# A change to a kernel

A Trainium2 kernel in raw Bass. Each change is traced through the code before it is run; then its result is given, and at the end why.

## The inputs

The reference program's inputs, by name, type and shape:

~~~text
L0_attn_x: float32 [1, 2048, 128]
L0_attn_wq: float32 [128, 128]
L0_attn_wk: float32 [128, 128]
L0_attn_wv: float32 [128, 128]
L0_attn_wo: float32 [128, 128]
L0_attn_w1: float32 [128, 352]
L0_attn_w2: float32 [352, 128]
L0_attn_w3: float32 [128, 352]
L0_attn_ln1_g: float32 [128]
L0_attn_ln1_b: float32 [128]
L0_attn_ln2_g: float32 [128]
L0_attn_ln2_b: float32 [128]
L0_ffn_gate_W: float32 [128, 8]
L0_ffn_mlp_W1: float32 [4, 128, 512]
L0_ffn_mlp_b1: float32 [4, 512]
L0_ffn_mlp_W2: float32 [4, 512, 128]
L0_ffn_mlp_b2: float32 [4, 128]
L0_ffn_kan_ln_g0: float32 [4, 128]
L0_ffn_kan_ln_b0: float32 [4, 128]
L0_ffn_kan_sl_W0: float32 [4, 1024, 256]
L0_ffn_kan_sl_b0: float32 [4, 256]
L0_ffn_kan_ln_g1: float32 [4, 256]
L0_ffn_kan_ln_b1: float32 [4, 256]
L0_ffn_kan_sl_W1: float32 [4, 2048, 128]
L0_ffn_kan_sl_b1: float32 [4, 128]
~~~

## The kernel

This version passes the check below. Parts that the changes do not touch are left out, as marked.

~~~python
from contextlib import ExitStack
import numpy as np
import concourse.bass as bass
from concourse import mybir
ALU = mybir.AluOpType
ACT = mybir.ActivationFunctionType
AX = mybir.AxisListType
F32 = mybir.dt.float32
BF16 = mybir.dt.bfloat16
F16 = mybir.dt.float16
I32 = mybir.dt.int32
U32 = mybir.dt.uint32
P = 128
T = 2048
NT = T // P
C = 128
NE = 8
# ... lines 18 to 41 left out
    sb, sem = k.sb, k.sem
# ... lines 43 to 78 left out
    sb = k.sb
# ... lines 80 to 96 left out
def moe_weights(nc, k, ctx, n):
    sb = lambda name, shape: ctx.enter_context(nc.sbuf_tensor(f"{name}_{n}", shape, F32))
# ... lines 99 to 119 left out
    q.dma_start(k.kan_w1[:, e], a.kan_sl_W1[e].rearrange("(c p g) o -> p c g o", p=P, g=G)
                ).then_inc(k.kan_loaded[n][e], 16)
N_MLP = E2 + 3
EARLY = 1
FOLDS = (G.bit_length() - 1) + ((F2C * G).bit_length() - 1)
def route(nc, k, a, n):
# ... lines 126 to 132 stand in the diff
        st = sb("st", [P, NT, 6])
        mv = sb("mv", [P, NT, 2])
        var_eps = sb("var_eps", [P, NT])
        var_eps2 = sb("var_eps2", [P, NT])
        rstd = sb("rstd", [P, NT])
        rstd2 = sb("rstd2", [P, NT])
# ... lines 139 to 142 left out
        prob = sb("prob", [P, NT, NE])
# ... lines 144 to 158 left out
        at = sb("at", [P, TOPK, NT])
# ... lines 160 to 192 left out
        with nc.Block() as block:
            @block.vector
            def _(dve):
# ... lines 196 to 213 left out
                for t in range(NT):
                    last = nc.vector.tensor_scalar(xn[:, t], k.xs[:, t], mv[:, t, 0:1], rstd[:, t:t + 1],
                                                   ALU.subtract, ALU.mult)
# ... lines 217 to 223 left out
                nc.vector.tensor_tensor(below[:], logit[:], bc(top[:], 2, NE),
                                        ALU.subtract).then_inc(below_ready, 1)
# ... lines 226 to 249 left out
                link(nc.vector.tensor_tensor(base[:], blocks_up_to[:], blocks[:], ALU.subtract))
# ... lines 251 to 253 left out
                link(nc.vector.tensor_tensor(up_to[:], up_to[:], tile_sum[:], ALU.subtract))
# ... lines 255 to 302 left out
                link(nc.vector.tensor_tensor(weighed[:], prob[:], chosen[:], ALU.mult))
                nc.vector.tensor_tensor(tmp[:], pick[:], bc(prob[:], 1, TOPK), ALU.mult)
# ... lines 305 to 318 left out
            def _(sp):
                if n == 0:
                    sp.dma_start(k.xs[:], a.x[0].rearrange("(t p) c -> p t c", p=P)).then_inc(k.x_loaded, 16)
                    load_shared(sp, k, a)
                load_mlps(sp, k, a, n)
                load_kan(sp, k, a, n, 0)
                rows = k.x_rows.rearrange("(h t p) c -> h p t c", h=2, p=P)
                sp.wait_ge(xn_ready, NT)
                sp.dma_start(rows[0], xn[:]).then_inc(k.rows_in_dram[n], 16)
                load_kan(sp, k, a, n, 1)
                sp.wait_ge(xh_ready, NT)
                sp.dma_start(rows[1], xh[:]).then_inc(k.rows_in_dram[n], 16)
                load_kan(sp, k, a, n, 2)
                load_kan(sp, k, a, n, 3)
                sp.wait_ge(k.rows_in_dram[n], 32)
            @block.gpsimd
            def _(pool):
                if n == 0:
                    make_constants(pool, k)
                    pool.wait_ge(k.const_made, k.N_CONST)
                pool.wait_ge(var_ready, 1)
                nc.gpsimd.tensor_tensor(rstd[:], var_eps[:], k.minus_half[:], ALU.pow).then_inc(rstd_ready, 1)
                pool.wait_ge(var_ready, 2)
                nc.gpsimd.tensor_tensor(rstd2[:], var_eps2[:], k.minus_half[:], ALU.pow).then_inc(rstd_ready, 1)
                if n == 0:
                    pool.wait_ge(k.kan_loaded[0][E2 - 1], 16 * 2)
                    by_rows = k.kan_w1[:, E2 - 1].rearrange("p c g o -> p (c g) o")
                    done = 0
                    for src, dst, rows in ((k.kan_w0[:, E2 - 1], fold0, G), (by_rows, fold1, F2C * G)):
                        while rows > 1:
                            rows //= 2
                            nc.gpsimd.tensor_tensor(dst[:, 0:rows], src[:, 0:rows], src[:, rows:2 * rows],
                                                    ALU.add).then_inc(folded, 1)
                            done += 1
                            pool.wait_ge(folded, done)
                            src = dst
                    assert done == FOLDS
# ... lines 356 to 407 left out
            def _(act):
                for g in range(NT // 4):
                    act.wait_ge(xT_ready, g + 1)
                    nc.scalar.copy(xnT[:, g * 4 * P:(g + 1) * 4 * P], xT_ps[g % 2][:]).then_inc(xT_copied, 1)
                act.wait_ge(rstd_ready, 2)
                for t in range(NT):
                    nc.scalar.activation(xh[:, t], xn[:, t], ACT.Copy, scale=rstd2[:, t:t + 1]).then_inc(xh_ready, 1)
                act.wait_ge(below_ready, 1)
                nc.scalar.activation(prob[:], below[:], ACT.Exp).then_inc(prob_ready, 1)
def load_experts(nc, eng, row):
    return nc.values_load_multi_w_load_instructions(
        row, engines=[eng.engine], min_val=0, max_val=E2 - 1,
        skip_runtime_bounds_check_because="the table counts the experts that end before a block, E2 - 1 at most")[1]
def mlp_blocks(nc, k, a, n):
# ... lines 422 to 428 stand in the diff
        hT = sb("m_hT", [P, FC, P])
        y = [sb(f"m_y{u}", [P, C]) for u in range(2)]
        rows_now = [sb(f"m_rows_now{u}", [P, 2], I32) for u in range(2)]
        xT_ps = ps("m_xT_ps", [P, P])
# ... lines 433 to 439 stand in the diff
        cleared, noted, rows_ready = sem("m_cleared"), sem("m_noted"), sem("m_rows_ready")
        def pairs(eng):
            return eng.value_load(k.n_pairs[0:1, 0:1], min_val=1, max_val=(MAXB + 2) // 2)
        def experts(eng, ii):
            return load_experts(nc, eng, k.experts[0:1, 0, bass.ds(ii, 1)])
        with nc.Block() as block:
            @block.gpsimd
            def _(pool):
                end = pairs(pool)
                def gather(u, rows):
                    pool.indirect_dma_start(
                        x_in[u][:], None, k.x_rows,
                        bass.IndirectOffsetOnAxis(ap=rows.bitcast(U32), axis=0)).then_inc(loaded[u], 16)
                def one_round(i, ii, u, first):
                    pool.wait_ge(turned, i + 2)
                    if not first:
                        pool.wait_ge(stored[u], ii * 16)
# ... lines 457 to 464 left out
                    pool.indirect_dma_start(
                        k.y_rows, bass.IndirectOffsetOnAxis(ap=rows_now[u][:, 1:2].bitcast(U32), axis=0),
                        y[u][:], None).then_inc(stored[u], 16)
# ... lines 468 to 476 left out
                for u in range(2):
                    pool.wait_ge(loaded[u], end * 16 + (32 - 16 * u))
                    pool.wait_ge(stored[u], end * 16)
                    pool.sem_inc(noted, 1)
            @block.tensor
            def _(pe):
                end = pairs(pe)
                def turn(u, nth):
                    pe.wait_ge(loaded[u], nth * 16)
# ... lines 486 to 513 left out
            def _(dve):
                end = pairs(dve)
                nc.vector.memset(hT[:], 0.0).then_inc(cleared, 1)
                dve.wait_ge(turned, 1)
                nc.vector.tensor_copy(xT[:], xT_ps[:]).then_inc(xT_ready, 1)
                with dve.Fori(0, end) as ii:
                    e_pair = experts(dve, ii)
                    for u in range(2):
                        i = 2 * ii + u
                        e_last, e = e_pair[u], e_pair[u + 1]
                        dve.wait_ge(z_done, i + 1)
                        nc.vector.tensor_tensor(z[:], z_ps[:], k.mlp_b1[:, bass.ds(e, 1)],
                                                ALU.add).then_inc(z_ready, 1)
                        dve.wait_ge(turned, i + 2)
                        nc.vector.tensor_copy(xT[:], xT_ps[:]).then_inc(xT_ready, 1)
                        dve.wait_ge(y_done, i + 1)
                        dve.wait_ge(y_free, i + 1)
                        nc.vector.tensor_tensor(y[u][:], y_ps[:], k.mlp_b2[:, bass.ds(e_last, 1)],
                                                ALU.add).then_inc(y_ready, 1)
            @block.scalar
            def _(act):
                end = pairs(act)
                act.wait_ge(cleared, 1)
                act.preload_act_table(ACT.Gelu)
                act.sem_inc(hT_ready, 1)
                with act.Fori(0, end) as ii:
                    for u in range(2):
                        act.wait_ge(zT_done, 2 * ii + u + 1)
                        nc.scalar.activation(hT[:], zT_ps[:], ACT.Gelu).then_inc(hT_ready, 1)
def kan_blocks(nc, k, a, n):
# ... lines 544 to 550 stand in the diff
        basis0 = sb("k_basis0", [P, G, P])
        z = sb("k_z", [P, F2])
        st = sb("k_st", [P, 6])
        mv = sb("k_mv", [P, 2])
        var_eps = sb("k_var_eps", [P, 1])
        rstd = sb("k_rstd", [P, 1])
        zn = sb("k_zn", [P, F2])
        h1T = sb("k_h1T", [P, F2C, P])
        tanh1 = sb("k_tanh1", [P, G, F2C, P])
        basis1 = sb("k_basis1", [P, G, F2C, P])
        y = [sb(f"k_y{u}", [P, C]) for u in range(2)]
        rows_now = [sb(f"k_rows_now{u}", [P, 2], I32) for u in range(2)]
        rows_first = sb("k_rows_first", [P, LEAD - 1, 2], I32)
        xT_ps = ps("k_xT_ps", [P, P])
# ... lines 565 to 571 stand in the diff
        z_done, z_ready, stats_done, var_ready = sem("k_z_done"), sem("k_z_ready"), sem("k_stats_done"), sem("k_var_ready")
        mean_ready, rstd_ready, zn_ready = sem("k_mean_ready"), sem("k_rstd_ready"), sem("k_zn_ready")
        znT_done, h1_ready = sem("k_znT_done"), sem("k_h1_ready")
        y_done, y_ready, y_free = sem("k_y_done"), sem("k_y_ready"), sem("k_y_free")
        noted, rows_ready = sem("k_noted"), sem("k_rows_ready")
        H0, H1 = 2, 4
        G0, G1 = G // H0, G // H1
# ... lines 579 to 582 left out
        with nc.Block() as block:
            @block.gpsimd
            def _(pool):
# ... lines 586 to 590 left out
                def gather(u, rows):
                    pool.indirect_dma_start(
                        x_in[u][:], None, k.x_rows,
                        bass.IndirectOffsetOnAxis(ap=rows.bitcast(U32), axis=0)).then_inc(loaded[u], 16)
                def one_round(i, ii, u, first):
                    pool.wait_ge(turned, i + 2)
                    if not first:
                        pool.wait_ge(stored[u], ii * 16)
# ... lines 599 to 609 left out
                    pool.indirect_dma_start(
                        k.y_rows, bass.IndirectOffsetOnAxis(ap=rows_now[u][:, 1:2].bitcast(U32), axis=0),
                        y[u][:], None).then_inc(stored[u], 16)
# ... lines 613 to 623 left out
                for u in range(2):
                    pool.wait_ge(loaded[u], end * 16 + (32 - 16 * u))
                    pool.wait_ge(stored[u], end * 16)
                    pool.sem_inc(noted, 1)
            @block.tensor
            def _(pe):
                end = pairs(pe)
                def turn(u, nth):
                    pe.wait_ge(loaded[u], nth * 16)
# ... lines 633 to 669 left out
            def _(dve):
# ... lines 671 to 684 left out
                with dve.Fori(0, end) as ii:
                    e_pair = experts(dve, ii)
                    for u in range(2):
# ... lines 688 to 691 left out
                        for h in range(H1):
                            if h == H1 - 1:
                                dve.wait_ge(z_done, i + 1)
                                nc.vector.tensor_tensor(z[:], k.kan_b0[:, bass.ds(e, 1)], z_ps[:],
                                                        ALU.subtract).then_inc(z_ready, 1)
# ... lines 697 to 709 left out
                        nc.vector.tensor_scalar(zn[:], z[:], mv[:, 0:1], rstd[:], ALU.subtract,
# ... lines 711 to 720 left out
                        nc.vector.tensor_tensor(y[u][:], k.kan_b1[:, bass.ds(e_last, 1)], y_ps[:],
                                                ALU.subtract).then_inc(y_ready, 1)
# ... lines 723 to 740 left out
                            if g % G1 == G1 - 1:
                                ins.then_inc(tanh1_done, 1)
                        act.wait_ge(h0_ready, i + 2)
                        act.wait_ge(basis0_ready, H0 * i + H0)
                        tanh0_parts()
def combine(nc, k, a, n, out):
# ... lines 747 to 754 stand in the diff
            @block.scalar
            def _(act):
                for g, part in enumerate(parts):
                    act.dma_start(got[:, 1, part], rows[:, 1, part]).then_inc(loaded[g], 16)
            @block.vector
            def _(dve):
                for g in range(NT // PART):
                    dve.wait_ge(loaded[g], 16 * TOPK)
                    for j in range(TOPK):
                        for t in range(g * PART, (g + 1) * PART):
                            last = nc.vector.scalar_tensor_tensor(k.xs[:, t], got[:, j, t], k.weight[:, j, t:t + 1],
                                                                  k.xs[:, t], ALU.mult, ALU.add)
                        if j == 0:
                            last.then_inc(first_added, 1)
                            dve.wait_ge(first_added, g + 1)
                    last.then_inc(x_ready, 1)
            @block.sync
            def _(sp):
                for g, part in enumerate(parts):
                    sp.dma_start(got[:, 0, part], rows[:, 0, part]).then_inc(loaded[g], 16)
                if out is not None:
                    tiles = out[0].rearrange("(t p) c -> p t c", p=P)
                    for g, part in enumerate(parts):
                        sp.wait_ge(x_ready, g + 1)
                        sp.dma_start(tiles[:, part], k.xs[:, part]).then_inc(k.stored_out, 16)
                    sp.wait_ge(k.stored_out, 16 * (NT // PART))
def moe(nc, k, a, n, out=None):
    with ExitStack() as ctx:
        moe_weights(nc, k, ctx, n)
        route(nc, k, a, n)
        mlp_blocks(nc, k, a, n)
        kan_blocks(nc, k, a, n)
        combine(nc, k, a, n, out)
NH = 16
# ... lines 789 to 804 left out
    link(last)
    for t in range(NT):
        last = dve.bn_aggr(mv[:, t], st[:, t])
    link(last)
    dve.tensor_scalar(var_eps[:], mv[:, :, 1], EPS, None, ALU.add).then_inc(ready, 1)
def project(nc, k, a, s):
# ... lines 811 to 817 stand in the diff
        n1T = sb("n1T", [P, T])
        w = sb("w", [P, 3, C])
        wp = sb("wp", [P, 4, C])
        cos = sb("cos", [P, T])
        sin = sb("sin", [P, T])
        st = sb("st", [P, NT, 6])
        mv = sb("mv", [P, NT, 2])
        rstd_sq = sb("rstd_sq", [P, NT])
        scale = sb("scale", [P, NT])
        var_eps = sb("var_eps", [P, NT])
        rstd = sb("rstd", [P, 2, NT])
        part = sb("part", [P, 2, PARTS, 2 * W4], BF16)
        by_cos = sb("by_cos", [P, W4])
        by_sin = sb("by_sin", [P, W4])
# ... lines 832 to 838 stand in the diff
        loaded, w_swapped, var_ready, rstd_ready = sem("loaded"), sem("w_swapped"), sem("var_ready"), sem("rstd_ready")
        n1_ready, nT_done, nT_ready = sem("n1_ready"), sem("nT_done"), sem("nT_ready")
        qk_done, qk_used, v_done, v_used = sem("qk_done"), sem("qk_used"), sem("v_done"), sem("v_used")
        rot_ready, hi_ready, rest_ready, mid_ready = sem("rot_ready"), sem("hi_ready"), sem("rest_ready"), sem("mid_ready")
        parts_ready, k_cleared, q_cleared = sem("parts_ready"), sem("k_cleared"), sem("q_cleared")
# ... lines 844 to 850 stand in the diff
        def key_rows(r0, r1, odd):
            return s.k_stack[r0:r1].bitcast(F32).rearrange("r (p two) t -> r two p t", two=2)[:, odd]
        def half(g):
            return slice((g % 2) * W4, (g % 2 + 1) * W4)
        def load_stack(q, odd, h, x, loaded_by_q):
            cols = slice(2 * h * W4, 2 * (h + 1) * W4)
# ... lines 857 to 868 left out
        with nc.Block() as block:
            @block.sync
            def _(sp):
                sp.dma_start(w[:, 0], a.wq).then_inc(loaded, 16)
                sp.dma_start(w[:, 1], a.wk).then_inc(loaded, 16)
                sp.dma_start(w[:, 2], a.wv).then_inc(loaded, 16)
                sp.dma_start(k.ln_vec[:], a.attn_ln).then_inc(loaded, 16)
                sp.dma_start(cos[:], a.cos).then_inc(loaded, 16)
                sp.dma_start(sin[:], a.sin).then_inc(loaded, 16)
# ... lines 878 to 882 left out
                def store_parts(h, x):
                    cols = slice(2 * h * W4, 2 * (h + 1) * W4)
# ... lines 885 to 929 left out
            def _(dve):
# ... lines 931 to 935 left out
                nc.vector.tensor_copy(s.ident16[:], k.ident[:]).then_inc(s.ident16_ready, 1)
# ... lines 937 to 941 left out
                for t in range(NT):
                    nc.vector.tensor_scalar(s.res[:, t], k.xs[:, t], mv[:, t, 0:1], rstd[:, 0, t:t + 1],
                                            ALU.subtract, ALU.mult)
                dve.wait_ge(rstd_ready, 2)
                link(nc.vector.tensor_tensor(scale[:], rstd[:, 0], rstd[:, 1], ALU.mult))
                for t in range(NT):
                    nc.vector.tensor_scalar(n1[:, t], k.xs[:, t], mv[:, t, 0:1], scale[:, t:t + 1],
                                            ALU.subtract, ALU.mult).then_inc(n1_ready, 1)
                dve.wait_ge(loaded, 16 * 6)
# ... lines 951 to 959 left out
                def values(g):
                    dst = s.v_parts[:, g * 4 + 1:(g + 1) * 4 + 1]
                    by_head = lambda x: x.rearrange("p (t h d) -> p t h d", t=4, h=NH)
                    dve.wait_ge(v_done, g + 1)
                    v = v_ps[:].rearrange("p t (h d) -> p t h d", h=NH)
                    link(nc.vector.tensor_copy(dst[:, :, :, 0:HD], v))
                    nc.vector.tensor_tensor(by_head(vrest[:]), v, dst[:, :, :, 0:HD], ALU.subtract).then_inc(v_used, 1)
                    dve.wait_ge(v_used, g + 1)
                    link(nc.vector.tensor_copy(dst[:, :, :, HD:2 * HD], by_head(vrest[:])))
                    link(nc.vector.tensor_tensor(dst[:, :, :, 2 * HD:3 * HD], by_head(vrest[:]),
                                                 dst[:, :, :, HD:2 * HD], ALU.subtract))
                def last_part(u):
                    x, g = 1 - u % 2, u // 2
                    dve.wait_ge(mid_ready, u + 1)
                    nc.vector.tensor_tensor(part[:, x, 2, half(g)], rest[:], part[:, x, 1, half(g)],
                                            ALU.subtract).then_inc(parts_ready, 1)
                for u in range(NU):
                    x, g = 1 - u % 2, u // 2
                    cols = slice(g * W4, (g + 1) * W4)
# ... lines 979 to 985 left out
                    if u % 2 == 0:
                        values(g)
# ... lines 988 to 991 left out
                    nc.vector.tensor_tensor(rest[:], turned_[:], part[:, x, 0, half(g)],
                                            ALU.subtract).then_inc(rest_ready, 1)
                last_part(NU - 1)
            @block.scalar
            def _(act):
                def chunk_T(g):
                    act.wait_ge(nT_done, g + 1)
                    nc.scalar.activation(n1T[:, g * W4:(g + 1) * W4], nT_ps[:], ACT.Identity,
# ... lines 1000 to 1006 left out
                act.wait_ge(loaded, 16 * 6)
# ... lines 1008 to 1019 left out
            def _(pe):
# ... lines 1021 to 1029 left out
                for u in range(NU):
# ... lines 1031 to 1039 left out
                                                    start=True, stop=True)
                        last.then_inc(v_done, 1)
                    if u >= 2:
                        pe.wait_ge(qk_used, u - 1)
                    nc.tensor.matmul(q_ps[x][0][:], wp[:, x], n1T[:, g * W4:(g + 1) * W4], start=True, stop=True)
                    nc.tensor.matmul(q_ps[x][1][:], wp[:, 2 + x], n1T[:, g * W4:(g + 1) * W4], start=True,
                                     stop=True).then_inc(qk_done, 1)
# ... lines 1047 to 1053 stand in the diff
        mpart = sb("mpart", [NH, PARTS, T], BF16)
        NG = NH // QK_G
        scored, reduced = sem("scored"), sem("reduced")
        mT_done, mT_ready = sem("mT_done"), sem("mT_ready")
        hi, rest1, mid, low, out_done, in_done = (sem("hi"), sem("rest1"), sem("mid"), sem("low"), sem("out_done"),
                                                 sem("in_done"))
        m_dram = nc.dram_tensor("m_parts", [PARTS, NH, T], BF16, kind="Internal").ap()
        with ExitStack() as psctx:
            sc_ps = [psctx.enter_context(nc.psum_tensor(f"x_sc_ps{g}", [P, QK_G, 2 * P], F32)) for g in range(NG)]
            with nc.Block() as block:
                @block.tensor
                def _(pe):
                    pe.wait_ge(s.mask_set, 3)
                    pe.wait_ge(s.ident16_ready, 1)
                    def scores(i, first):
                        keys = P if first else 2 * P
                        for g in range(NG):
                            if not first:
                                pe.wait_ge(reduced, i * NG + g - NG + 1)
                            for b in range(QK_G // 2):
                                h = g * QK_G + 2 * b
                                bank = sc_ps[g][:, 2 * b:2 * b + 2, 2 * P - keys:]
                                nc.tensor.matmul(bank, s.ident16[:], s.mask[:, :, 2 * P - keys:],
                                                 start=True, stop=False)
                                for j in range(2):
                                    q = s.q_stack[:, h // 2, bass.ds(i * P, P)]
                                    kk = s.k_stack[:, h + j, bass.ds(i * P - (keys - P), keys)]
                                    last = nc.tensor.matmul(bank[:, j], q, kk, start=False, stop=(j == 1))
                            last.then_inc(scored, 1)
                    scores(0, True)
                    with pe.Fori(1, NT) as i:
                        scores(i, False)
                @block.vector
                def _(dve):
                    def reduce(i, first):
                        for g in range(NG):
                            dve.wait_ge(scored, i * NG + g + 1)
                            src = sc_ps[g][:, :, P:] if first else sc_ps[g][:]
                            dst = minus_max[:, bass.ds(i, 1), g * QK_G:(g + 1) * QK_G]
                            nc.vector.tensor_reduce(dst, src, AX.X, ALU.max, negate=True).then_inc(reduced, 1)
# ... lines 1094 to 1099 stand in the diff
            def _(pe):
                for t in range(NT):
                    last = nc.tensor.transpose(mT_ps[t // 4][:, (t % 4) * P:(t % 4 + 1) * P], minus_max[:, t],
                                               k.ident[:])
                    if t % 4 == 3:
                        last.then_inc(mT_done, 1)
            @block.vector
            def _(dve):
                for g in range(NT // 4):
                    dve.wait_ge(mT_done, g + 1)
                    last = nc.vector.tensor_copy(mT[:, g * 4 * P:(g + 1) * 4 * P], mT_ps[g][:])
                last.then_inc(mT_ready, 1)
                dve.wait_ge(mT_ready, 1)
                nc.vector.tensor_copy(mpart[:, 0], mT[:]).then_inc(hi, 1)
                dve.wait_ge(hi, 1)
                nc.vector.tensor_tensor(mrest[:], mT[:], mpart[:, 0], ALU.subtract).then_inc(rest1, 1)
                dve.wait_ge(rest1, 1)
                nc.vector.tensor_copy(mpart[:, 1], mrest[:]).then_inc(mid, 1)
                dve.wait_ge(mid, 1)
                nc.vector.tensor_tensor(mpart[:, 2], mrest[:], mpart[:, 1], ALU.subtract).then_inc(low, 1)
            @block.sync
            def _(sp):
                sp.wait_ge(low, 1)
                sp.dma_start(m_dram.rearrange("r h t -> h r t"), mpart[:]).then_inc(out_done, 16)
                sp.wait_ge(out_done, 16)
                for odd in range(2):
                    row = 64 * odd + M_ROW
                    sp.dma_start(s.q_stack[row:row + PARTS, :, 0:T],
                                 m_dram.rearrange("r (p two) t -> two r p t", two=2)[odd]).then_inc(in_done, 16)
                sp.wait_ge(in_done, 32)
def attend(nc, k, a, s):
# ... lines 1131 to 1137 stand in the diff
        prob = [prob_bufs[0], prob_bufs[1], prob_bufs[2], prob_bufs[1]]
        hi = [sb(f"hi{u}", [P, NH, 2 * P], F16) for u in range(2)]
        low = [sb(f"low{u}", [P, NH, 2 * P], F16) for u in range(2)]
        total = sb("total", [P, NH, HD])
        inv = sb("inv", [P, NH])
        sc_ps = [ps(f"sc_ps{g}", [P, QK_G, 2 * P]) for g in range(2)]
        o_ps = [ps(f"o_ps{u}", [P, NH, VW]) for u in range(2)]
        scored, exp_done, out_done = sem("scored"), sem("exp_done"), sem("out_done")
        hi_act, hi_dve = sem("hi_act"), sem("hi_dve")
        low_pool, low_dve = sem("low_pool"), sem("low_dve")
        total_ready, inv_ready, att_ready = sem("total_ready"), sem("inv_ready"), sem("att_ready")
        cleared = sem("cleared")
        def head_slice(g):
            return slice(g * QK_G, (g + 1) * QK_G)
        def all_rounds(eng, one_round):
            for j in range(2):
                one_round(j, j, first=(j == 0), second=(j == 1))
            with eng.Fori(1, NT // 2) as jj:
                for u in range(2):
                    one_round(2 * jj + u, u, first=False, second=False)
        with nc.Block() as block:
# ... lines 1159 to 1168 stand in the diff
                        for m, (p_, tile) in enumerate(terms):
                            last = nc.tensor.matmul(o_ps[u][:, h], p_, s.v_parts[:, bass.ds(tile, 1), h],
                                                    start=(m == 0), stop=(m == 3))
                    last.then_inc(out_done, 1)
                def one_round(j, u, first, second):
                    for g in range(NG):
                        if g >= 2 or not first:
# ... lines 1176 to 1185 left out
                        if not first:
                            if g == 0 and not second:
                                pe.wait_ge(att_ready, j - 1)
                            values(j - 1, 1 - u, g)
                pe.wait_ge(cleared, 2)
                pe.sem_inc(att_ready, 1)
                all_rounds(pe, one_round)
                pe.wait_ge(att_ready, NT - 1)
                for g in range(NG):
                    values(NT - 1, 1, g)
            @block.scalar
            def _(act):
# ... lines 1198 to 1208 stand in the diff
                    if not first:
                        act.wait_ge(out_done, j * NG + g - 3)
                    nc.scalar.copy(hi[u][:, head_slice(g)], prob[g][:]).then_inc(hi_act, 1)
                def one_round(j, u, first, second):
                    exp(j, 0, first)
# ... lines 1214 to 1229 stand in the diff
                def round_off(j, u, g, first):
                    dve.wait_ge(exp_done, j * NG + g + 1)
                    if not first:
# ... lines 1233 to 1242 stand in the diff
                    dve.wait_ge(out_done, j * NG + NG)
                    sums = o_ps[u][:, :, 0:PARTS * HD].rearrange("p h (r d) -> p h d r", r=PARTS)
                    nc.vector.tensor_reduce(total[:], sums, AX.X, ALU.add).then_inc(total_ready, 1)
                    nc.vector.reciprocal(inv[:], o_ps[u][:, :, PARTS * HD]).then_inc(inv_ready, 1)
                    dve.wait_ge(total_ready, j + 1)
                    dve.wait_ge(inv_ready, j + 1)
                    nc.vector.tensor_tensor(
                        s.att[:, bass.ds(j, 1)].rearrange("p t (h d) -> p (t h) d", h=NH), total[:],
                        bc(inv[:], 2, HD), ALU.mult).then_inc(att_ready, 1)
# ... lines 1252 to 1260 stand in the diff
                nc.vector.memset(low[1][:].bitcast(F32), 0.0).then_inc(cleared, 1)
                all_rounds(dve, one_round)
                normalize(NT - 2, 0)
                dve.wait_ge(att_ready, NT)
                normalize(NT - 1, 1)
def finish_attention(nc, k, a, s):
# ... lines 1267 to 1273 stand in the diff
        st = sb("st", [P, NT, 6])
        mv = sb("mv", [P, NT, 2])
        var_eps = sb("var_eps", [P, NT])
        rstd = sb("rstd", [P, NT])
        n2 = [sb(f"n2{u}", [P, 4, C]) for u in range(2)]
        n2T = [sb(f"n2T{u}", [P, W4]) for u in range(2)]
        gate = sb("gate", [P, 3, W4])
        hid = [sb(f"hid{u}", [P, 3, W4]) for u in range(2)]
        T_ps = [ps(f"T_ps{u}", [P, W4]) for u in range(2)]
        w_ps = [ps(f"w_ps{u}", [P, 4, C]) for u in range(2)]
        u1_ps = [ps(f"u1_ps{x}", [P, W4]) for x in range(2)]
        u3_ps = [ps(f"u3_ps{x}", [P, W4]) for x in range(2)]
# ... lines 1286 to 1290 left out
        y_done, h_added, x_ready = sem("y_done"), sem("h_added"), sem("x_ready")
        def chunk(g):
            return slice(4 * g, 4 * g + 4)
        with nc.Block() as block:
            @block.tensor
            def _(pe):
# ... lines 1297 to 1330 left out
                def by_w2(g):
# ... lines 1332 to 1334 left out
                    else:
                        pe.wait_ge(x_ready, g - 1)
# ... lines 1337 to 1380 left out
            def _(pool):
                for g in range(NCH):
                    pool.wait_ge(var_ready, g + 1)
                    nc.gpsimd.tensor_tensor(rstd[:, chunk(g)], var_eps[:, chunk(g)], k.minus_half[:, chunk(g)],
                                            ALU.pow).then_inc(rstd_ready, 1)
            @block.vector
            def _(dve):
                def normalize(g):
# ... lines 1389 to 1391 left out
                    for t in range(4):
                        at = 4 * g + t
                        last = nc.vector.tensor_scalar(n2[g % 2][:, t], s.res[:, at], mv[:, at, 0:1],
                                                       rstd[:, at:at + 1], ALU.subtract, ALU.mult)
# ... lines 1396 to 1417 left out
                def add_ffn(g):
                    dve.wait_ge(y_done, g + 1)
                    nc.vector.tensor_tensor(k.xs[:, chunk(g)], k.xs[:, chunk(g)], w_ps[g % 2][:],
                                            ALU.add).then_inc(x_ready, 1)
# ... lines 1422 to 1433 left out
def attention(nc, k, a):
    with ExitStack() as ctx:
        sb = lambda name, shape, dt=F32: ctx.enter_context(nc.sbuf_tensor(f"s_{name}", shape, dt))
        s = Names()
        s.res = sb("res", [P, NT, C])
        s.wo = sb("wo", [P, C])
        s.w1 = sb("w1", [P, HID])
        s.w3 = sb("w3", [P, HID])
# ... lines 1442 to 1448 stand in the diff
            s.q_stack = sb2("q_stack", [P, PAIRS, T + P], BF16)
            s.k_stack = sb2("k_stack", [P, NH, T], BF16)
            s.v_parts = sb2("v_parts", [P, NT + 1, NH, VW], BF16)
            s.mask = sb2("mask", [P, 2, 2 * P], BF16)
            s.ident16 = sb2("ident16", [P, P], BF16)
            project(nc, k, a, s)
            maxima(nc, k, a, s)
# ... lines 1456 to 1491 stand in the diff
        "L0_ffn_kan_ln_b0", "L0_ffn_kan_sl_W0", "L0_ffn_kan_sl_b0", "L0_ffn_kan_ln_g1", "L0_ffn_kan_ln_b1",
        "L0_ffn_kan_sl_W1", "L0_ffn_kan_sl_b1"]
def kernel(**inputs):
    import concourse.bacc as bacc
    from concourse.bass_utils import run_bass_kernel_spmd
    nc = bacc.Bacc("TRN2", target_bir_lowering=False, num_devices=1)
# ... lines 1498 to 1521 left out
~~~

## The check

Each version is built for the chip and then run in the instruction-level simulator with its race detector on. The run must end, and the outputs must be finite and agree with the reference within bounds. A version can fail by a data race, a semaphore race, a deadlock, NaN or inf, wrong values, a read of memory that it has not written, or a refusal by the build. The simulator fills memory that was never written with NaN and refuses most reads of bytes that still belong to an earlier tile.

## Change 1, to the kernel above

~~~diff
--- before.py
+++ after.py
@@ -126,7 +126,7 @@
     with ExitStack() as ctx:
         sb = lambda name, shape, dt=F32: ctx.enter_context(nc.sbuf_tensor(f"{name}_{n}", shape, dt))
         ps = lambda name, shape: ctx.enter_context(nc.psum_tensor(f"{name}_{n}", shape, F32))
-        sem = lambda name: k.phase_sem(f"{name}_{n}")
+        sem = lambda name: k.moe_sem(name)
         xn = sb("xn", [P, NT, C])
         xnT = sb("xnT", [P, NT * P])
         xh = sb("xh", [P, NT, C])
@@ -422,7 +422,7 @@
     with ExitStack() as ctx:
         sb = lambda name, shape, dt=F32: ctx.enter_context(nc.sbuf_tensor(f"{name}_{n}", shape, dt))
         ps = lambda name, shape: ctx.enter_context(nc.psum_tensor(f"{name}_{n}", shape, F32))
-        sem = lambda name: k.phase_sem(f"{name}_{n}")
+        sem = lambda name: k.moe_sem(name)
         x_in = [sb(f"m_x_in{u}", [P, C]) for u in range(2)]
         xT = sb("m_xT", [P, P])
         z = sb("m_z", [P, F])
@@ -433,7 +433,7 @@
         z_ps = ps("m_z_ps", [P, F])
         zT_ps = ps("m_zT_ps", [P, FC, P])
         y_ps = ps("m_y_ps", [P, C])
-        loaded, stored = ([sem(f"m_{x}{u}") for u in range(2)] for x in ("loaded", "stored"))
+        loaded, stored = ([k.sem(f"m_{x}{u}_{n}") for u in range(2)] for x in ("loaded", "stored"))
         turned, xT_ready = sem("m_turned"), sem("m_xT_ready")
         z_done, z_ready, zT_done = sem("m_z_done"), sem("m_z_ready"), sem("m_zT_done")
         hT_ready, y_done, y_ready, y_free = sem("m_hT_ready"), sem("m_y_done"), sem("m_y_ready"), sem("m_y_free")
@@ -544,7 +544,7 @@
     with ExitStack() as ctx:
         sb = lambda name, shape, dt=F32: ctx.enter_context(nc.sbuf_tensor(f"{name}_{n}", shape, dt))
         ps = lambda name, shape: ctx.enter_context(nc.psum_tensor(f"{name}_{n}", shape, F32))
-        sem = lambda name: k.phase_sem(f"{name}_{n}")
+        sem = lambda name: k.moe_sem(name)
         x_in = [sb(f"k_x_in{u}", [P, C]) for u in range(2)]
         h0T = sb("k_h0T", [P, P])
         tanh0 = sb("k_tanh0", [P, G, P])
@@ -565,7 +565,7 @@
         z_ps = ps("k_z_ps", [P, F2])
         znT_ps = ps("k_znT_ps", [P, F2C, P])
         y_ps = ps("k_y_ps", [P, C])
-        loaded, stored = ([sem(f"k_{x}{u}") for u in range(2)] for x in ("loaded", "stored"))
+        loaded, stored = ([k.sem(f"k_{x}{u}_{n}") for u in range(2)] for x in ("loaded", "stored"))
         turned, h0_ready = sem("k_turned"), sem("k_h0_ready")
         tanh0_done, basis0_ready = sem("k_tanh0_done"), sem("k_basis0_ready")
         tanh1_done, basis1_ready = sem("k_tanh1_done"), sem("k_basis1_ready")
@@ -747,8 +747,8 @@
     PART = 4
     with ExitStack() as ctx:
         got = ctx.enter_context(nc.sbuf_tensor(f"got_{n}", [P, TOPK, NT, C], F32))
-        loaded = [k.phase_sem(f"got_loaded{g}_{n}") for g in range(NT // PART)]
-        first_added, x_ready = (k.phase_sem(f"{x}_{n}") for x in ("first_added", "x_ready"))
+        loaded = [k.moe_sem(f"got_loaded{g}") for g in range(NT // PART)]
+        first_added, x_ready = (k.moe_sem(x) for x in ("first_added", "x_ready"))
         rows = k.y_rows[0:TOPK * T].rearrange("(j t p) c -> p j t c", j=TOPK, p=P)
         parts = [slice(g * PART, (g + 1) * PART) for g in range(NT // PART)]
         with nc.Block() as block:
@@ -811,7 +811,7 @@
     with ExitStack() as ctx:
         sb = lambda name, shape, dt=F32: ctx.enter_context(nc.sbuf_tensor(f"a_{name}", shape, dt))
         ps = lambda name, shape: ctx.enter_context(nc.psum_tensor(f"a_{name}", shape, F32))
-        sem = lambda name: k.phase_sem(f"a_{name}")
+        sem = lambda name: k.sem(f"a_{name}")
         W4 = 4 * P
         NCH = NT // 4
         n1 = sb("n1", [P, NT, C])
@@ -832,7 +832,6 @@
         turned_ = sb("turned", [P, W4])
         rest = sb("rest", [P, W4])
         vrest = sb("vrest", [P, W4])
-        vrest2 = sb("vrest2", [P, W4])
         nT_ps = ps("nT_ps", [P, W4])
         q_ps = [[ps(f"q_ps{x}{y}", [P, W4]) for y in range(2)] for x in range(2)]
         v_ps = ps("v_ps", [P, 4, C])
@@ -844,7 +843,6 @@
         parts_out = [sem(f"parts_out{x}") for x in range(2)]
         v_set, k_ones = sem("v_set"), sem("k_ones")
         stacked = [sem("stacked"), k.sem("stacked_by_pool")]
-        v_hi, v_rest, v_mid, v_rest2, v_split = sem("v_hi"), sem("v_rest"), sem("v_mid"), sem("v_rest2"), sem("v_split")
         step = sem("step")
         parts_dram = nc.dram_tensor("qk_parts", [2, 2, PARTS, HD * PAIRS, T], BF16, kind="Internal").ap()
         NU = 2 * NCH
@@ -1047,7 +1045,7 @@
 def maxima(nc, k, a, s):
     with ExitStack() as ctx:
         sb = lambda name, shape, dt=F32: ctx.enter_context(nc.sbuf_tensor(f"x_{name}", shape, dt))
-        sem = lambda name: k.phase_sem(f"x_{name}")
+        sem = lambda name: k.sem(f"x_{name}")
         minus_max = sb("minus_max", [P, NT, NH])
         mT = sb("mT", [NH, T])
         mrest = sb("mrest", [NH, T])
@@ -1094,6 +1092,10 @@
                     reduce(0, True)
                     with dve.Fori(1, NT) as i:
                         reduce(i, False)
+                @block.gpsimd
+                def _(pool):
+                    for used in k.moe_sems.values():
+                        pool.sem_clear(used)
         mT_ps = [ctx.enter_context(nc.psum_tensor(f"x_mT_ps{g}", [NH, 4 * P], F32)) for g in range(NT // 4)]
         with nc.Block() as block:
             @block.tensor
@@ -1131,7 +1133,7 @@
     with ExitStack() as ctx:
         sb = lambda name, shape, dt=F32: ctx.enter_context(nc.sbuf_tensor(f"p_{name}", shape, dt))
         ps = lambda name, shape: ctx.enter_context(nc.psum_tensor(f"p_{name}", shape, F32))
-        sem = lambda name: k.phase_sem(f"p_{name}")
+        sem = lambda name: k.sem(f"p_{name}")
         NG = NH // QK_G
         assert NG == 4
         prob_bufs = [sb(f"prob{g}", [P, QK_G, 2 * P]) for g in range(3)]
@@ -1159,10 +1161,7 @@
             @block.tensor
             def _(pe):
                 def values(j, u, g):
-                    if g == 0:
-                        pe.wait_ge(low_pool, j + 1)
-                    else:
-                        pe.wait_ge(low_dve, j * 3 + g)
+                    pe.wait_ge(low_dve if g % 2 else low_pool, j * 2 + g // 2 + 1)
                     for h in range(g * QK_G, (g + 1) * QK_G):
                         terms = [(x[w_][:, h, c * P:(c + 1) * P], tile)
                                  for w_, c, tile in ((1 - u, 1, j), (u, 0, j + 1)) for x in (hi, low)]
@@ -1198,11 +1197,13 @@
                 def exp(j, g, first):
                     act.wait_ge(scored, j * NG + g + 1)
                     if g == 0 and not first:
-                        act.wait_ge(low_pool, j)
+                        act.wait_ge(low_pool, j * 2 - 1)
                     if g == 1 and not first:
-                        act.wait_ge(low_dve, j * 3)
+                        act.wait_ge(low_dve, j * 2)
+                    if g == 2 and not first:
+                        act.wait_ge(low_pool, j * 2)
                     if g == 3:
-                        act.wait_ge(low_dve, j * 3 + 1)
+                        act.wait_ge(low_dve, j * 2 + 1)
                     nc.scalar.activation(prob[g][:], sc_ps[g % 2][:], ACT.Exp).then_inc(exp_done, 1)
                 def round_off(j, u, g, first):
                     act.wait_ge(exp_done, j * NG + g + 1)
@@ -1214,16 +1215,19 @@
                     exp(j, 1, first)
                     round_off(j, u, 0, first)
                     exp(j, 2, first)
-                    round_off(j, u, 2, first)
                     exp(j, 3, first)
                 act.preload_act_table(ACT.Exp)
                 all_rounds(act, one_round)
             @block.gpsimd
             def _(pool):
                 def one_round(j, u, first, second):
-                    pool.wait_ge(hi_act, j * 2 + 1)
-                    nc.gpsimd.tensor_tensor(low[u][:, head_slice(0)], prob[0][:], hi[u][:, head_slice(0)],
-                                            ALU.subtract).then_inc(low_pool, 1)
+                    for g in (0, 2):
+                        if g == 0:
+                            pool.wait_ge(hi_act, j + 1)
+                        else:
+                            pool.wait_ge(hi_dve, j * 3 + 2)
+                        nc.gpsimd.tensor_tensor(low[u][:, head_slice(g)], prob[g][:], hi[u][:, head_slice(g)],
+                                                ALU.subtract).then_inc(low_pool, 1)
                 all_rounds(pool, one_round)
             @block.vector
             def _(dve):
@@ -1233,10 +1237,7 @@
                         dve.wait_ge(out_done, j * NG + g - 3)
                     nc.vector.tensor_copy(hi[u][:, head_slice(g)], prob[g][:]).then_inc(hi_dve, 1)
                 def remainder(j, u, g):
-                    if g == 2:
-                        dve.wait_ge(hi_act, j * 2 + 2)
-                    else:
-                        dve.wait_ge(hi_dve, j * 2 + (g + 1) // 2)
+                    dve.wait_ge(hi_dve, j * 3 + g)
                     nc.vector.tensor_tensor(low[u][:, head_slice(g)], prob[g][:], hi[u][:, head_slice(g)],
                                             ALU.subtract).then_inc(low_dve, 1)
                 def normalize(j, u):
@@ -1252,9 +1253,9 @@
                 def one_round(j, u, first, second):
                     round_off(j, u, 1, first)
                     remainder(j, u, 1)
+                    round_off(j, u, 2, first)
                     if not first and not second:
                         normalize(j - 2, u)
-                    remainder(j, u, 2)
                     round_off(j, u, 3, first)
                     remainder(j, u, 3)
                 nc.vector.memset(hi[1][:].bitcast(F32), 0.0).then_inc(cleared, 1)
@@ -1267,7 +1268,7 @@
     with ExitStack() as ctx:
         sb = lambda name, shape, dt=F32: ctx.enter_context(nc.sbuf_tensor(f"f_{name}", shape, dt))
         ps = lambda name, shape: ctx.enter_context(nc.psum_tensor(f"f_{name}", shape, F32))
-        sem = lambda name: k.phase_sem(f"f_{name}")
+        sem = lambda name: k.sem(f"f_{name}")
         W4 = 4 * P
         NCH = NT // 4
         attT = [sb(f"attT{u}", [P, W4]) for u in range(2)]
@@ -1442,7 +1443,7 @@
         s.w2 = sb("w2", [P, 3, C])
         k.ln_vec = sb("ln_vec", [P, 4])
         s.tail_loaded, s.mask_set = k.sem("tail_loaded"), k.sem("mask_set")
-        s.ident16_ready, s.prob_free = k.sem("ident16_ready"), k.sem("prob_free")
+        s.ident16_ready = k.sem("ident16_ready")
         with ExitStack() as stacks:
             sb2 = lambda name, shape, dt=F32: stacks.enter_context(nc.sbuf_tensor(f"s_{name}", shape, dt))
             s.att = None
@@ -1456,36 +1457,25 @@
             s.att = sb2("att", [P, NT, C])
             attend(nc, k, a, s)
             finish_attention(nc, k, a, s)
-def phase_semaphores(nc, k, ctx):
-    k.phase_sems = []
-    def phase_sem(name):
-        k.phase_sems.append(ctx.enter_context(nc.semaphore(name)))
-        return k.phase_sems[-1]
-    k.phase_sem = phase_sem
-def clear_phase_semaphores(nc, k):
-    with nc.Block() as block:
-        @block.gpsimd
-        def _(pool):
-            for s in k.phase_sems:
-                pool.sem_clear(s)
 def macaron(nc, a, out):
     with ExitStack() as ctx:
         k = Names()
         k.sb = lambda name, shape, dt=F32: ctx.enter_context(nc.sbuf_tensor(name, shape, dt))
         k.sem = lambda name: ctx.enter_context(nc.semaphore(name))
+        k.moe_sems = {}
+        def moe_sem(name):
+            if name not in k.moe_sems:
+                k.moe_sems[name] = k.sem(name)
+            return k.moe_sems[name]
+        k.moe_sem = moe_sem
         k.x_rows = nc.dram_tensor("x_rows", [2 * T, C], F32, kind="Internal").ap()
         k.y_rows = nc.dram_tensor("y_rows", [ROWS_OUT, C], F32, kind="Internal").ap()
         k.xs = k.sb("xs", [P, NT, C])
         constants(nc, k)
         moe_tensors(nc, k)
-        with ExitStack() as first:
-            phase_semaphores(nc, k, first)
-            moe(nc, k, a, 0)
-            attention(nc, k, a)
-            clear_phase_semaphores(nc, k)
-        with ExitStack() as second:
-            phase_semaphores(nc, k, second)
-            moe(nc, k, a, 1, out)
+        moe(nc, k, a, 0)
+        attention(nc, k, a)
+        moe(nc, k, a, 1, out)
 _INS = ["L0_attn_x", "L0_attn_wq", "L0_attn_wk", "L0_attn_wv", "L0_attn_wo", "L0_attn_w1", "L0_attn_w2",
         "L0_attn_w3", "L0_attn_ln1_g", "L0_attn_ln1_b", "L0_attn_ln2_g", "L0_attn_ln2_b", "L0_ffn_gate_W",
         "L0_ffn_mlp_W1", "L0_ffn_mlp_b1", "L0_ffn_mlp_W2", "L0_ffn_mlp_b2", "L0_ffn_kan_ln_g0",
~~~

### Trace

1. Hunks in order.
 - route, mlp_blocks, kan_blocks: `sem` becomes `k.moe_sem(name)`, with no `_{n}`.
 - mlp and kan `loaded`, `stored`: become `k.sem(f"m_{x}{u}_{n}")` and `k.sem(f"k_{x}{u}_{n}")`, fresh for each n.
 - combine: `got_loaded{g}`, `first_added`, `x_ready` become shared.
 - project: `k.sem`; `vrest2` and five `v_*` semaphores go.
 - maxima: `k.sem`; its first block gains Pool clears of all `k.moe_sems`.
 - attend: `k.sem`. Group 2's hi moves from ScalarE to VectorE and its low from VectorE to Pool. Waits on `low_pool`, `low_dve`, `hi_act`, `hi_dve` are renumbered, and `normalize` now follows `round_off` of group 2.
 - finish_attention: `k.sem`. attention: `prob_free` goes.
 - macaron: the phase stacks and the final clear block go; `moe_sem` is a dictionary of semaphores.

2. Shared semaphores. `moe(…, 0)` leaves each at its final count. `moe(…, 1)` uses absolute counts from zero again, for example `sp.wait_ge(xn_ready, NT)` with NT = 16. Without a clear, that wait would pass at once. The clear is `for used in k.moe_sems.values(): pool.sem_clear(used)`. It is generated after `moe(nc, k, a, 0)` has filled the dictionary and before moe 1 is built, so every name registered by moe 0 is covered.

3. Can a clear meet a pending wait or increment? It stands in maxima's first block, after project's block. That block's other engines touch `scored`, `reduced`, `mask_set` and `ident16_ready`, all made by `k.sem`. The last moe 0 waits are in combine, such as `dve.wait_ge(loaded[g], 16 * TOPK)`, which takes both DMAs of each part to their full count. `x_ready` is incremented but not waited on when `out is None`. VectorE's last increment is followed by its project work on `k.xs`, then by the end of project's block. Project's block and maxima's own blocks pass data with no printed semaphore (`s.q_stack`, and `minus_max` into the transpose block), so the passing code already needs the block boundary to order engines. By the same boundary the clear precedes moe 1, with two more attention functions in between.

4. The uncleared DMA semaphores. `loaded` and `stored` of mlp and kan are now separate for n = 0 and n = 1, so each starts at zero. Their closing waits, `loaded[u] >= end * 16 + (32 - 16 * u)`, count within one n. The names `m_loaded0_0` and `m_loaded0_1` differ.

5. Do two parts of one moe pass now share a name by accident? mlp names begin `m_` and kan names `k_`; combine uses `got_loaded0..3`, `first_added`, `x_ready`. Printed route names are `xn_ready`, `xh_ready`, `var_ready`, `rstd_ready`, `xT_ready`, `xT_copied`, `below_ready`, `prob_ready` and `folded`. None coincide. Attention names made through its functions' own `sem` carry `a_`, `x_`, `p_` or `f_`; combine's `x_ready` is not a maxima name, and finish's is `f_x_ready`. Route's own list of semaphores is left out.

6. Semaphore total. The first phase held M + A besides the base. Now it is M + 8 (a second set of `loaded` and `stored`) + A − 6, a growth of 2. The Trainium skill's overview gives 256 per core. The base list is left out, so no total can be formed; the growth is small.

7. Removed names. `values` in project uses `vrest` and `link`, never `vrest2` or `v_hi` and its siblings. No printed line uses `prob_free`. SBUF shrinks by 2 KiB per partition while project runs.

8. attend, counts per round j. `hi_act` rises by 1 (group 0). `hi_dve` rises by 3, in the order 1, 2, 3. `low_pool` rises by 2, in the order 0, 2. `low_dve` rises by 2, in the order 1, 3. For j = 0: Pool waits `hi_act >= 1`, then `hi_dve >= 2`; VectorE's `remainder` waits `hi_dve >= 1` and `>= 3`. For j = 7: `hi_act >= 8`, `hi_dve >= 23`, remainders 22 and 24. Each is exactly the producer's increment. For j = 15: Pool's second wait is 47, the second of 46, 47, 48.

9. PE waits. `pe.wait_ge(low_dve if g % 2 else low_pool, j * 2 + g // 2 + 1)`. For j = 0: pool 1, dve 1, pool 2, dve 2. For j = 15: 31, 31, 32, 32, the final values. A low increment follows the hi of the same group, so hi is covered too, and the previous round's buffers are covered by the monotone counts. Could Pool's group 2 increment arrive before group 0's? Each Q7 core takes its share in order, and the GPSIMD page of the Trainium skill makes completion require all eight cores, so the second cannot complete first. Its warning about cross-core reads does not apply: Pool's two subtractions read and write different head slices.

10. prob reuse, with `prob[3]` being `prob[1]`. Group 0 in round j waits `low_pool >= 2j - 1`, the previous round's group 0 (1 at j = 1, 29 at j = 15). Group 1 waits `low_dve >= 2j`, the previous group 3, last reader of that buffer. Group 2 now has a Pool reader on another engine; the new wait `low_pool >= 2j` is exactly that reader, and Pool itself waited for VectorE's copy of `prob[2]`. Group 3 waits `low_dve >= 2j + 1`, this round's group 1. For j = 1 these are 1, 2, 2, 3. All three buffers are protected.

11. hi and low reuse. Round j overwrites buffer u, last read by `values(j - 1, 1 - u, g)`, whose count is 4(j − 1) + g + 1 = 4j + g − 3. VectorE's `round_off` for group 2 waits `j * NG + g - 3`; at j = 1 that is 3. Pool's low for group 2 follows `hi_dve`, hence that wait, and covers the same head slice. The VectorE memsets of `hi[1]` and `low[1]` come before Pool's first write to `low[1]`: PE waits `cleared, 2` before any `out_done`, and round 1 waits for `out_done`.

12. Operands of the moved work. Pool reads `prob[2]` (fp32, SBUF) and `hi` (fp16, SBUF) and writes `low` (fp16, SBUF), as it already does for group 0; no PSUM operand appears. VectorE's copy of group 2 is the form it uses for groups 1 and 3.

13. Deadlock? Round j: besides `scored`, exp 0 and exp 1 wait for round j − 1's lows. ScalarE's hi 0 needs `out_done >= 4j - 3`, PE's first values, which needs `low_pool >= 2j - 1`. Exp 2 needs `low_pool >= 2j`, from Pool's group 2 of round j − 1; that needs hi 2 of round j − 1, which VectorE issues before `normalize`. Exp 3 needs remainder 1, issued by VectorE before hi 2. PE's values(j − 1) groups 1 and 3 need round j − 1 remainders.
 `normalize(j - 2)` needs `out_done >= 4j - 4`, already met since hi 1 waited for 4j − 2. PE's `att_ready >= j - 1` needs normalize(j − 3), done in VectorE's round j − 1, whose preceding hi 2 needs round j − 1's exp 2 and values(j − 2, 2), earlier on PE. No dependency points forward. The PE lines that gate `sc_ps` are left out; `exp_done` still counts four per round on one engine in order.

14. Tail. The last VectorE round is 15; `normalize(14, 0)` takes `att_ready` to 1 + 15 = 16 = NT, after `pe.wait_ge(att_ready, NT - 1)` has been met. `normalize(15, 1)` waits `out_done >= 64`, which PE's final four values supply. Counts match.

15. Weighing. The riskiest new access is Pool's read of `prob[2]` against the next round's exp, closed by `act.wait_ge(low_pool, j * 2)`. The riskiest new semaphore use is the clear in maxima, closed by its place in a block between the two moe passes. What remains is the unseen semaphore lists and total. The forecast is a pass.

Verdict before the run: it passes the check (chance of passing: 86 in 100).

### Result

The version passed the check.

## Why change 1 passed

A near version failed with a semaphore race:

~~~text
SemaphoreRace: Pool (I-5366) drains, which waits for semaphore $135 m_loaded1 to reach 368, the software DGE's count for the DMAs it queued on it, but the semaphore is at 192 after being decremented or cleared without a dma_reset: on hardware Pool is still waiting (dma_reset the semaphore before clearing it).
~~~

From that version to this one:

~~~diff
--- before.py
+++ after.py
@@ -434,5 +434,5 @@
         zT_ps = ps("m_zT_ps", [P, FC, P])
         y_ps = ps("m_y_ps", [P, C])
-        loaded, stored = ([sem(f"m_{x}{u}") for u in range(2)] for x in ("loaded", "stored"))
+        loaded, stored = ([k.sem(f"m_{x}{u}_{n}") for u in range(2)] for x in ("loaded", "stored"))
         turned, xT_ready = sem("m_turned"), sem("m_xT_ready")
         z_done, z_ready, zT_done = sem("m_z_done"), sem("m_z_ready"), sem("m_zT_done")
@@ -566,5 +566,5 @@
         znT_ps = ps("k_znT_ps", [P, F2C, P])
         y_ps = ps("k_y_ps", [P, C])
-        loaded, stored = ([sem(f"k_{x}{u}") for u in range(2)] for x in ("loaded", "stored"))
+        loaded, stored = ([k.sem(f"k_{x}{u}_{n}") for u in range(2)] for x in ("loaded", "stored"))
         turned, h0_ready = sem("k_turned"), sem("k_h0_ready")
         tanh0_done, basis0_ready = sem("k_tanh0_done"), sem("k_basis0_ready")
@@ -833,5 +833,4 @@
         rest = sb("rest", [P, W4])
         vrest = sb("vrest", [P, W4])
-        vrest2 = sb("vrest2", [P, W4])
         nT_ps = ps("nT_ps", [P, W4])
         q_ps = [[ps(f"q_ps{x}{y}", [P, W4]) for y in range(2)] for x in range(2)]
@@ -845,5 +844,4 @@
         v_set, k_ones = sem("v_set"), sem("k_ones")
         stacked = [sem("stacked"), k.sem("stacked_by_pool")]
-        v_hi, v_rest, v_mid, v_rest2, v_split = sem("v_hi"), sem("v_rest"), sem("v_mid"), sem("v_rest2"), sem("v_split")
         step = sem("step")
         parts_dram = nc.dram_tensor("qk_parts", [2, 2, PARTS, HD * PAIRS, T], BF16, kind="Internal").ap()
@@ -1446,5 +1444,5 @@
         k.ln_vec = sb("ln_vec", [P, 4])
         s.tail_loaded, s.mask_set = k.sem("tail_loaded"), k.sem("mask_set")
-        s.ident16_ready, s.prob_free = k.sem("ident16_ready"), k.sem("prob_free")
+        s.ident16_ready = k.sem("ident16_ready")
         with ExitStack() as stacks:
             sb2 = lambda name, shape, dt=F32: stacks.enter_context(nc.sbuf_tensor(f"s_{name}", shape, dt))
~~~

The likeliest place to break is the new clear, `for used in k.moe_sems.values(): pool.sem_clear(used)`. By the message, the software DGE keeps its own count for the DMAs that Pool queued on a semaphore, and a clear without a `dma_reset` does not lower that count. That rule comes from the message.

In the near version `m_loaded1` came from `moe_sem`, so one semaphore served both passes and was cleared between them. Pool's drain expected 368 and found 192; the missing 176 fits a first pass whose count was wiped. Both are one more than a number of pairs, times 16 (11 and 12 sixteens), as the end wait on `loaded[1]` requires.

Here `k.sem(f"m_{x}{u}_{n}")` and its `k_` twin keep Pool's printed gather and scatter semaphores out of `k.moe_sems`. The printed shared DMA semaphores, such as `got_loaded{g}`, are issued from `act` or `sp`.

The kernel before the change also cleared such semaphores, last in its phase, just before the `first` stack closed, and took new ones afterwards. Likely that release protected it; its code is not printed.

On a chip. No chip run of this version is shown, and a pass in the simulator leaves that open.

The trace in hindsight. The forecast was right. Step 4 holds the deciding lines: separate `loaded` and `stored` for each n. It rests on "each starts at zero" and leaves out the software DGE's count, which a clear does not lower; step 15 closes the clear by its block alone. So the main risk is closed in effect but not for its reason. The counts of steps 8 to 11, 13 and 14 come out the same on recount, as does the growth of 2 in step 6. Step 3 rests on block boundaries, step 5 on printed names only, step 6 on an unseen base list and step 13 on unseen PE lines. The pass settles those doubts for the simulator.

To carry over. When semaphores are pooled across passes and cleared between them, list which ones Pool's own DMAs increment: keep those out of the clear, or reset the DMA count first as the message says.
